# A change to a kernel

A Trainium2 kernel in raw Bass. Each change is traced through the code before it is run; then its result is given, and at the end why.

## The inputs

From the reference program:

~~~python
kernel_name = 'mk_adj_ffn_d1_adj_r2_1264e5'
_drawn_inputs = setup_inputs
def setup_inputs(seed: int=0):
    np.random.seed(seed)
    _w = jnp.asarray
    def _rec_inputs():
        import jax
        import jax.numpy as jnp
        _gk = jax.random.key(seed)
        x = -0.0002928 + 1 * jax.random.normal(jax.random.fold_in(_gk, 1), (4096, 256), jnp.float32)
        _w = (1.0 + jnp.arange(4096, dtype=jnp.float32)) ** (-0.5)
        _w = _w / _w.mean()
        _pij = jnp.clip(0.00390625 * _w[:, None] * _w[None, :], 0.0, 1.0)
        _a = jax.random.uniform(jax.random.fold_in(_gk, 2), (4096, 4096)) < _pij
        _a = jnp.logical_or(_a, jnp.swapaxes(_a, -1, -2))
        _a = jnp.logical_or(_a, jnp.eye(4096, dtype=bool))
        _af = _a.astype(jnp.float32)
        _af = _af * jax.random.uniform(jax.random.fold_in(_gk, 3), (4096, 4096), jnp.float32, 0.05, 5.41998)
        adj = _af
        return (x, adj)
    x, adj = _rec_inputs()
    def _L0_gnn_setup():
        import jax, jax.numpy as jnp
        import numpy as np
        N = 4096
        D = 256
        EPS = 1e-12
        key = jax.random.key(seed)
        k1, k2 = jax.random.split(key)
        cur = jax.random.normal(k1, (N, D), dtype=jnp.float32)
        incidence_m = jax.random.normal(k2, (N, N), dtype=jnp.float32)
        return {'cur': cur, 'incidence_m': incidence_m}
    _L0_gnn_all = _L0_gnn_setup()
    _L0_gnn_in = {k: v for k, v in _L0_gnn_all.items() if k in ()}
    del _L0_gnn_all
    def _L0_ffn_setup():
        import jax, jax.numpy as jnp
        import numpy as np
        D = 256
        F = 1024
        E = 8
        K = 2
        B, S = (2, 2048)
        key = jax.random.key(seed)
        ks = jax.random.split(key, 8)
        sd = 1.0 / np.sqrt(D)
        sf = 1.0 / np.sqrt(F)
        return {'x': jax.random.normal(ks[0], (B, S, D), dtype=jnp.float32), 'router_w': jax.random.uniform(ks[1], (D, E), jnp.float32, -sd, sd), 'router_b': jax.random.uniform(ks[2], (E,), jnp.float32, -sd, sd), 'w1': jax.random.uniform(ks[3], (E, D, F), jnp.float32, -sd, sd), 'b1': jax.random.uniform(ks[4], (E, F), jnp.float32, -sd, sd), 'w2': jax.random.uniform(ks[5], (E, F, D), jnp.float32, -sf, sf), 'b2': jax.random.uniform(ks[6], (E, D), jnp.float32, -sf, sf)}
    _L0_ffn_all = _L0_ffn_setup()
    _L0_ffn_in = {k: v for k, v in _L0_ffn_all.items() if k in ('router_w', 'router_b', 'w1', 'b1', 'w2', 'b2')}
    del _L0_ffn_all
    return {'x': x, 'adj': adj, 'L0_ffn_router_w': _L0_ffn_in['router_w'], 'L0_ffn_router_b': _L0_ffn_in['router_b'], 'L0_ffn_w1': _L0_ffn_in['w1'], 'L0_ffn_b1': _L0_ffn_in['b1'], 'L0_ffn_w2': _L0_ffn_in['w2'], 'L0_ffn_b2': _L0_ffn_in['b2']}
def setup_inputs(seed=0):
    import zlib
    import numpy as np
    out = dict(_drawn_inputs(seed))
    spreads = {}
    factors = {'L0_ffn_b1': 5.751, 'L0_ffn_b2': 4.614}
    for name, (base, spread) in spreads.items():
        noise = np.random.default_rng([zlib.crc32(name.encode()), seed]).standard_normal(out[name].shape)
        drawn = base * np.exp(spread * noise) if base else spread * noise
        out[name] = jnp.asarray(drawn.astype(out[name].dtype))
    for name, factor in factors.items():
        out[name] = (out[name] * factor).astype(out[name].dtype)
    return out
~~~

## The kernel

This version passes the check below. Parts that the changes do not touch are left out, as marked.

~~~python
from contextlib import ExitStack
import concourse.bass as bass
from concourse import mybir
ALU = mybir.AluOpType
ACT = mybir.ActivationFunctionType
AX_X = mybir.AxisListType.X
F32 = mybir.dt.float32
F32R = mybir.dt.float32r
F16 = mybir.dt.float16
BF16 = mybir.dt.bfloat16
U8 = mybir.dt.uint8
I32 = mybir.dt.int32
U32 = mybir.dt.uint32
P = 128
# ... lines 15 to 24 left out
def is_static(v):
    return isinstance(v, int)
def wait(eng, semaphore, value):
    if is_static(value) and value <= 0:
        return
    eng.wait_ge(semaphore, value)
def gnn_moe_kernel(nc, x, adj, router_w, router_b, w1, b1, w2, b2, out):
    N, D = x.shape
    E, _, F = w1.shape
    DC = D // P
    JC = N // P
    NT = N // P
# ... lines 37 to 40 left out
    XCH = 4
    ctx = ExitStack()
    with ctx:
# ... lines 44 to 49 left out
        W = F * D // P
        WH = W // 2
        FC = F // P
        TT = 2 * P
        EXPERT_TILES = 2 * N // TT + E - 1
        FULL_TILES = 2 * N // TT
# ... lines 56 to 63 left out
        W_TOTAL = 2 * D - 2
        w_hl = nc.dram_tensor("split_weights", [E, 2, P, 2, W], F16, kind="Internal").ap()
        xtab = nc.dram_tensor("token_inputs", [N, D + 4], U32, kind="Internal").ap()
# ... lines 67 to 76 left out
        earlier = sb("earlier", [P, P], BF16)
# ... lines 78 to 100 left out
        c2 = sb("out_scale", [P, E], F32)
# ... lines 102 to 110 left out
        n_ended = sb("n_ended", [P, EXPERT_TILES], F32)
        hop = sb("hop", [P, EXPERT_TILES], F32)
        row_f = sb("row_f", [P, EXPERT_TILES], F32)
        tile_row = sb("tile_row", [P, EXPERT_TILES], I32)
        tile_expert = sb("tile_expert", [P, EXPERT_TILES], I32)
        full_row = sb("full_row", [P, EARLY], I32)
        full_expert = sb("full_expert", [P, EARLY], I32)
        tiles_used = sb("tiles_used", [P, 1], I32)
        tok = sb("tok", [P, 4, 2, D], F32)
# ... lines 120 to 124 left out
        xhl = sb("xhl", [P, 2, 2, D], F16)
# ... lines 126 to 158 left out
        cur = sb("cur", [P, JC, 2, D], F32R, st2)
        cur32 = cur[:, :, :, :].bitcast(F32)
        with ExitStack() as st1:
            cur_f = sb("cur_f", [P, 2, XCH, D], F32, st1)
# ... lines 163 to 166 left out
        with ExitStack() as st1:
            x_in = sb("x_in", [P, 4, XCH, D], F32, st1)
# ... lines 169 to 171 left out
        acc_ps = ps("acc_ps", [P, 2, 2 * D], F32, st2)
# ... lines 173 to 175 left out
        ID, FIRST, GAP = D, D + 1, D + 1 + E
# ... lines 177 to 183 left out
        pool_waited, act_waited = sem("pool_waited"), sem("act_waited")
# ... lines 185 to 192 left out
        x2_ready, x2_stats, x2_moments, sd_ready, rstd_ready = (
            sem("x2_ready"), sem("x2_stats"), sem("x2_moments"), sem("sd_ready"), sem("rstd_ready"))
# ... lines 195 to 207 left out
        b2_all = sb("b2_all", [P, E, D], F32)
# ... lines 209 to 212 left out
        h_hl = [h_hl0, h_hl1]
        y_odd = sb("y_odd", [P, 2, D], F32)
# ... lines 215 to 222 left out
        wrap, which_run = runs_of(112, EXPERT_TILES), runs_of(152, EXPERT_TILES)
        ended = runs_of(256, EXPERT_TILES * 2 * E).rearrange("p (s e) -> p s e", e=2 * E)
        hops = runs_of(1024, EXPERT_TILES * 2 * E).rearrange("p (s e) -> p s e", e=2 * E)
        gap_exp = sb("gap_exp", [P, 2, 2], F32)
        gate_den = sb("gate_den", [P, 2, 2], F32)
        gate_num = sb("gate_num", [P, 2, 2], F32)
        h_ps = ps("h_ps", [P, FC, TT], F32)
        y_ps = ps("y_ps", [P, 2, 2, D], F32)
# ... lines 231 to 247 left out
        product2, y1_ready, y_ready, scattered = sem("product2"), sem("y1_ready"), sem("y_ready"), sem("scattered")
        def spread(ap, shape):
            return ap.broadcast_to(shape)
        def parts(t, u, h):
            if is_static(t) and t >= LATE:
                return pay_last[:, t - LATE, :].bitcast(F16)[:, h * D:(h + 1) * D]
# ... lines 254 to 260 left out
        def late_slot(s):
            return 4 + s % 4 if s < FULL_TILES + 4 else s % 4
        def experts_looped(eng, step, after=None):
            always = lambda s: ExitStack()
            for s in range(XS):
                step(s, s, always, full_expert)
                if after is not None:
                    after(s)
            with eng.Fori(2, EARLY // 4) as i:
                for u in range(4):
                    step(i * 4 + u, 4 + u, always, full_expert)
            eng.wait_ge(routed, 1)
            with eng.Fori(EARLY // 4, FULL_TILES // 4) as i:
                for u in range(4):
                    step(i * 4 + u, 4 + u, always, tile_expert)
            used = eng.value_load(tiles_used[0:1, 0:1], min_val=FULL_TILES, max_val=EXPERT_TILES)
            asked = lambda s: eng.If(used > s) if s >= FULL_TILES else ExitStack()
            for s in range(FULL_TILES, EXPERT_TILES):
                step(s, late_slot(s), asked, tile_expert)
            return asked
# ... lines 281 to 283 left out
        def arrived(sp, e):
            sp.wait_ge(w_arrived[e % 2], 16 * ((e + 1) // 2))
            sp.sem_inc(w_resident, 1)
        def take(sp, s, r, rows_of):
            if not is_static(s) or XS <= s < FULL_TILES + 4:
                sp.wait_ge(product1, (s - 3) * (FC // 2))
                sp.sem_inc(sp_waited, 1)
                sp.wait_ge(scattered, (s - 3) * 32)
                sp.sem_inc(sp_waited, 1)
            row = sp.value_load(rows_of[0:1, bass.ds(s, 1)], min_val=0, max_val=TABLE_END)
            for h in range(2):
                sp.dma_start_transpose(x_t[:, r, :, h * P:(h + 1) * P], xs[bass.ds(row + h * P, P), 0:D].bitcast(F16)
                                       ).then_inc(x_landed[r], 16)
            sp.dma_start(meta[:, r, :, :], xs[bass.ds(row, TT), D:D + 2 + E].rearrange("(h p) c -> p h c", p=P)
                         ).then_inc(meta_landed[r], 16)
        def sp_experts(sp):
# ... lines 300 to 303 left out
            sp.sem_inc(w_resident, 1)
# ... lines 305 to 311 left out
            sp.dma_start(b2_all[:].rearrange("p e d -> p (e d)"),
                         b2.rearrange("(o e) d -> o (e d)", o=1).broadcast_to([P, E * D])).then_inc(b2_loaded, 16)
# ... lines 314 to 328 left out
            with sp.Fori(EARLY // 4, FULL_TILES // 4) as i:
                for u in range(4):
                    take(sp, i * 4 + u, 4 + u, tile_row)
            for s in range(FULL_TILES, EXPERT_TILES):
                take(sp, s, late_slot(s), tile_row)
            for s in range(FULL_TILES, EXPERT_TILES):
# ... lines 335 to 337 left out
        def clear_end(eng, e):
            end = eng.value_load(base_i[0:1, e:e + 1], min_val=0, max_val=TABLE_END)
            eng.dma_start(xs[bass.ds(end, TT), :].rearrange("(h p) c -> p h c", p=P), pad_rows[:]).then_inc(pads_written, 16)
        def tiles_of(counts, n):
            return spread(counts.rearrange("p (o e) -> p o e", o=1), [1, n, counts.shape[1]])
        def lanes_of(n, m):
            return spread(lanes[0:1, 0:n].rearrange("p (j o) -> p j o", o=1), [1, n, m])
        def dve_full_tiles(dve, part):
            V = nc.vector
            one = slice(0, 1)
            if part == 0:
# ... lines 349 to 355 left out
                V.tensor_tensor_scan(tile_end[one], ones_row[one, 0:E], n_tiles_i[one], 0.0, ALU.mult, ALU.add).then_inc(full_table, 1)
                V.tensor_scalar(skip[one], n_tiles_i[one], -float(TT), float(REGION), ALU.mult, ALU.add).then_inc(full_table, 1)
            if part == 1:
# ... lines 359 to 361 left out
                V.tensor_tensor(full_hops[one], full_ended[one], tiles_of(skip[one], EARLY), ALU.mult).then_inc(full_table, 1)
                V.tensor_reduce(n_ended[one, 0:EARLY], full_ended[one], AX_X, ALU.add).then_inc(full_table, 1)
            if part == 2:
                dve.wait_ge(full_table, 8)
                V.tensor_reduce(hop[one, 0:EARLY], full_hops[one], AX_X, ALU.add).then_inc(full_table, 1)
                V.tensor_scalar(full_expert[one], n_ended[one, 0:EARLY], float(E - 1), None, ALU.min).then_inc(full_table, 1)
                dve.wait_ge(full_table, 9)
                V.scalar_tensor_tensor(row_f[one, 0:EARLY], lanes[one, 0:EARLY], float(TT), hop[one, 0:EARLY], ALU.mult, ALU.add
# ... lines 370 to 372 left out
        def dve_scales(dve):
# ... lines 374 to 376 left out
            V.scalar_tensor_tensor(bound[:], w_norm[:, 0, :], float(D) ** 0.5, b_norm[:], ALU.mult, ALU.add).then_inc(scale_steps, 1)
            dve.wait_ge(scale_steps, 1)
            V.tensor_scalar(bound_c[:], bound[:], TINY, 1.0 / H_TOP, ALU.max, ALU.mult).then_inc(scale_steps, 1)
            dve.wait_ge(scale_steps, 2)
            V.reciprocal(h_scale[:], bound_c[:]).then_inc(scale_steps, 1)
            dve.wait_ge(scale_steps, 3)
            V.scalar_tensor_tensor(ch[:], h_scale[:], 1.0 / (X_SCALE * W_TOP), w_norm[:, 0, :], ALU.mult, ALU.mult).then_inc(scaled, 1)
            V.tensor_tensor(b1s[:], b1t[:], spread(h_scale[:].rearrange("p (e o) -> p e o", o=1), [P, E, FC]), ALU.mult).then_inc(scaled, 1)
            V.scalar_tensor_tensor(c2[:], bound_c[:], 1.0 / W_TOP, w_norm[:, 1, :], ALU.mult, ALU.mult).then_inc(scaled, 1)
        def dve_tables(dve, part):
            V = nc.vector
            one = slice(0, 1)
            if part == 0:
                dve.wait_ge(rank_read, 2 * (NT // 4))
                dve.wait_ge(xnT_psum, NT)
                dve.wait_ge(xlo_ready, NT)
                for b in range(2):
                    dve.wait_ge(x2_stored[b], 16 * (NT // 2))
                V.tensor_copy(base_i[:], base[:]).then_inc(bases_ready, 1)
                V.tensor_tensor(n_tok[one], base[one], region[one], ALU.subtract).then_inc(table, 1)
                V.memset(run_row[one], float(TABLE_END)).then_inc(table, 1)
                V.tensor_copy(runs[one, 0:E], n_tiles_i[one]).then_inc(table, 1)
                dve.wait_ge(table, 3)
                V.tensor_scalar(run_pad[one], n_tok[one], float(TT - 1), None, ALU.add).then_inc(table, 1)
                V.tensor_copy(run_row[one, 0:E], region[one]).then_inc(table, 1)
                V.scalar_tensor_tensor(run_row[one, E:2 * E], runs[one, 0:E], float(TT), region[one], ALU.mult, ALU.add).then_inc(table, 1)
                dve.wait_ge(table, 6)
                V.tensor_scalar(run_all[one], run_pad[one], 8, None, ALU.arith_shift_right).then_inc(table, 1)
                V.tensor_tensor(run_step[one], run_row[one, 1:2 * E + 1], run_row[one, 0:2 * E], ALU.subtract).then_inc(table, 1)
                dve.wait_ge(table, 8)
                V.tensor_tensor(runs[one, E:2 * E], run_all[one], runs[one, 0:E], ALU.subtract).then_inc(table, 1)
                dve.wait_ge(table, 9)
                V.tensor_tensor_scan(run_end[one], ones_row[one, 0:2 * E], runs[one], 0.0, ALU.mult, ALU.add).then_inc(table, 1)
                V.scalar_tensor_tensor(run_skip[one], runs[one], -float(TT), run_step[one], ALU.mult, ALU.add).then_inc(table, 1)
                dve.wait_ge(table, 11)
                V.tensor_tensor(ended[one], tiles_of(run_end[one], EXPERT_TILES), lanes_of(EXPERT_TILES, 2 * E), ALU.is_le
                                ).then_inc(table, 1)
            if part == 1:
                dve.wait_ge(table, 12)
                V.tensor_tensor(hops[one], ended[one], tiles_of(run_skip[one], EXPERT_TILES), ALU.mult).then_inc(table, 1)
                V.tensor_reduce(n_ended[one], ended[one], AX_X, ALU.add).then_inc(table, 1)
                dve.wait_ge(table, 14)
                V.tensor_reduce(hop[one], hops[one], AX_X, ALU.add).then_inc(table, 1)
                V.tensor_scalar(wrap[one], n_ended[one], float(E), -float(E), ALU.is_ge, ALU.mult).then_inc(table, 1)
                dve.wait_ge(table, 16)
                V.tensor_tensor(which_run[one], n_ended[one], wrap[one], ALU.add).then_inc(table, 1)
                V.scalar_tensor_tensor(row_f[one], lanes[one, 0:EXPERT_TILES], float(TT), hop[one], ALU.mult, ALU.add).then_inc(table, 1)
                dve.wait_ge(table, 18)
                V.tensor_scalar(tile_expert[one], which_run[one], float(E - 1), None, ALU.min).then_inc(table, 1)
                V.tensor_copy(tiles_used[one], run_end[one, 2 * E - 1:2 * E]).then_inc(table, 1)
                dve.wait_ge(table, 20)
                V.tensor_scalar(tile_row[one], row_f[one], float(TABLE_END), None, ALU.min).then_inc(routed, 1)
        def tile_e(eng, s, experts_of):
            return eng.value_load(experts_of[0:1, bass.ds(s, 1)], min_val=0, max_val=E - 1)
        def landed(s, r):
            if is_static(s):
                return 64 if s >= FULL_TILES + 4 else 32 * max(1, s // 4)
            return (s - (r - 4)) * 8
        def meta_came(s, r):
            if is_static(s):
                return 32 if s >= FULL_TILES + 4 else 16 * max(1, s // 4)
            return (s - (r - 4)) * 4
        def pe_experts(pe, after_first, after_second):
            pe.wait_ge(full_routed, 1)
            def first_product(s, r, experts_of):
                e = tile_e(pe, s, experts_of)
                pe.wait_ge(w_resident, e + 1)
                pe.wait_ge(x_landed[r], landed(s, r))
                for f in range(FC):
                    if f % 2 == 0:
                        wait(pe, relu_ready, (s - 1) * FC + f + 2)
                    o = h_ps[:, f, :]
                    n = 0
                    for wh, xh in ((0, 0), (0, 1), (1, 0)):
                        for c in range(DC):
                            m = nc.tensor.matmul(o, w_res[:, bass.ds(e, 1), 0, wh, c * F + f * P:c * F + (f + 1) * P
                                                          ].rearrange("p o f -> p (o f)"),
                                                 x_t[:, r, xh * DC + c, :], start=(n == 0), stop=(n == 3 * DC - 1))
                            n += 1
                    if f % 2 == 1:
# ... lines 457 to 477 stand in the diff
                        second_product(s - 2, r % 2, experts_of)
                    if is_static(s):
                        after_second(s - 2)
                with has(s):
                    first_product(s, r, experts_of)
            has = experts_looped(pe, step, after_first)
            for s in (EXPERT_TILES - 2, EXPERT_TILES - 1):
                with has(s):
                    second_product(s, s % 2, tile_expert)
        def act_experts(act, after):
            act.wait_ge(full_routed, 1)
            act.wait_ge(scaled, 3)
            act.wait_ge(w_parted, 4 * E - 2)
            def shares(s, r):
                act.wait_ge(meta_landed[r], meta_came(s, r))
                wait(act, gate_steps, (s - 1) * 3)
                nc.scalar.activation(gap_exp[:, r % 2, :], meta[:, r, :, E + 1].bitcast(F32), ACT.Exp).then_inc(exp_ready, 1)
            def hidden(s, u, part, experts_of):
                e = tile_e(act, s, experts_of)
                for f in range(part * FC // 2, (part + 1) * FC // 2):
                    if f % 2 == 0:
                        act.wait_ge(product1, s * (FC // 2) + f // 2 + 1)
                    if f % (FC // 2) == 0:
                        wait(act, h_lo_ready, (s - 1) * 2 + f // (FC // 2) + 1)
                    nc.scalar.activation(h_f[:, f, :], h_ps[:, f, :], ACT.Relu, bias=b1s[:, bass.ds(e, 1), f],
                                         scale=ch[:, bass.ds(e, 1)]).then_inc(relu_ready, 1)
# ... lines 504 to 510 stand in the diff
                        nc.scalar.activation(h_hl[u][:, 0, fs, :], h_f[:, fs, :], ACT.Copy).then_inc(h_hi_ready, 1)
            def step(s, r, has, experts_of):
                with has(s):
                    if is_static(s) and s == 2:
                        shares(0, 0)
                        shares(1, 1)
                    if not is_static(s) or s >= 2:
                        shares(s, r)
                    hidden(s, r % 2, 0, experts_of)
                    hidden(s, r % 2, 1, experts_of)
            experts_looped(act, step, after)
        def dve_experts(dve, after):
            V = nc.vector
            dve.wait_ge(full_routed, 1)
            def share(s, r, experts_of):
# ... lines 526 to 532 stand in the diff
                dve.wait_ge(gate_steps, s * 3 + 2)
                V.reciprocal(gate_den[:, u, :], gate_den[:, u, :]).then_inc(gate_steps, 1)
            def split_hidden(s, u):
                for h in range(2):
                    dve.wait_ge(h_hi_ready, s * 2 + h + 1)
                    fs = slice(h * FC // 2, (h + 1) * FC // 2)
# ... lines 539 to 558 stand in the diff
                    share(1, 1, experts_of)
                if not is_static(s) or s >= 2:
                    with has(s - 2):
                        combine(s - 2, r % 2, experts_of)
                with has(s):
                    if not is_static(s) or s >= 2:
                        share(s, r, experts_of)
                    split_hidden(s, r % 2)
            has = experts_looped(dve, step, after)
            for s in (EXPERT_TILES - 2, EXPERT_TILES - 1):
                with has(s):
                    combine(s, s % 2, tile_expert)
        def pool_experts(pool, after):
            pool.wait_ge(pads_cleared, 16)
            for b in range(2):
                pool.wait_ge(x2_stored[b], 16 * (NT // 2))
            def scatter(s, r):
# ... lines 576 to 594 stand in the diff
                for u in range(4):
                    step(4 * i + u, u, i)
            with eng.Fori(first, NT // 4 - last) as i:
                for u in range(4):
                    step(i * 4 + u, u, i)
            for i in range(NT // 4 - last, NT // 4):
                for u in range(4):
                    step(4 * i + u, u, i)
        @block.sync
        def _(sp):
            def load_x(c):
                if c >= 4:
                    sp.wait_ge(cur_hi_ready, c - 3)
                sp.dma_start(x_in[:, c % 4, :, :], x[c * XCH * P:(c + 1) * XCH * P, :].rearrange("(t p) d -> p t d", p=P)
                             ).then_inc(x_loaded[c % 4], 16)
            def load_adj(t, u):
                wait(sp, transposed, GROUPS * (t - RING) + GROUPS)
                sp.dma_start(adj_t[:, u, :], adj[bass.ds(t * P, P), :]).then_inc(adj_loaded[u], 16)
            def load_res(t, u):
                wait(sp, part_x_ready, t - 1)
                sp.dma_start(x_res[:, u % 2, :], x[bass.ds(t * P, P), :]).then_inc(res_loaded[u % 2], 16)
            def load_weights(e, which):
                n = e * 2 + which
                if is_static(n) and n == 0:
                    sp.wait_ge(cur_ready, NT // XCH)
                wait(sp, w_parted, (n - 2) * 2 + 2)
                x_e = expert_of(e)
                src = (w1[bass.ds(x_e, 1), :, :].rearrange("o (c p) f -> p (o c) f", p=P) if which == 0 else
                       w2[bass.ds(x_e, 1), :, :].rearrange("o (c p) d -> p (o c) d", p=P))
                sp.dma_start(w_in[:, which, :].rearrange("p (c f) -> p c f", c=DC if which == 0 else FC), src
                             ).then_inc(w_loaded[which], 16)
            def store_weights(e, which):
                sp.wait_ge(w_parted, (e * 2 + which) * 2 + 2)
                sp.dma_start(w_hl[bass.ds(expert_of(e), 1), which, :, :, :].rearrange("o p h w -> p (o h) w"), w_parts[:]
                             ).then_inc(w_stored, 16)
            def load_batch(i):
                for b in range(2):
                    sp.wait_ge(xhl_stored[b], i * 32)
                    sp.sem_inc(sp_waited, 1)
                if not is_static(i) or i >= 2:
                    sp.wait_ge(row_scattered, (i - 1) * 128)
                    sp.sem_inc(sp_waited, 1)
                if is_static(i) and i == 1:
                    sp.wait_ge(ids_stored, 16)
                sp.dma_start(pay[:, :, 0:D + 1], xtab[bass.ds((i - 1) * (BT * P), BT * P), 0:D + 1].rearrange("(t p) d -> p t d", p=P)
                             ).then_inc(pay_loaded, 16)
            def step(t, u, i):
                if not is_static(t) or t + 3 < NT:
                    load_adj(t + 3, (u + 3) % 4)
                load_res(t, u)
                if u % 2 == 0:
                    if not is_static(i) or i >= 1:
                        store_weights(i - 1, u // 2)
                    load_weights(i, u // 2)
                if u == 3 and (not is_static(i) or i >= 1):
                    load_batch(i)
                if is_static(t) and t >= NT - 2:
                    if t == NT - 1:
                        sp.wait_ge(full_routed, 1)
                        sp.wait_ge(row_scattered, (NT // 4 - 2) * 128)
                        sp.wait_ge(inc_ready, GROUPS * t)
                        for s in range(2):
                            take(sp, s, s, full_row)
                    sp.wait_ge(w_stored, 16 * 2 * (t - NT + 3))
                    sp.wait_ge(transposed, GROUPS * t)
                    load_expert(sp, t - NT + 3)
            for c in range(2):
                load_x(c)
            load_adj(0, 0)
            for c in range(2, NT // XCH):
                load_x(c)
            load_adj(1, 1)
            load_adj(2, 2)
            sp.wait_ge(constants_set, 11)
            sp.dma_start(out[N:PADS, :].rearrange("(h p) d -> p h d", p=P), pad_rows[:, :, 0:D].bitcast(F32)).then_inc(pads_cleared, 16)
            sp.dma_start(xs[TABLE_END:TABLE_END + TT, :].rearrange("(h p) c -> p h c", p=P), pad_rows[:]).then_inc(pads_written, 16)
            sp.dma_start(xtab[:, D:D + 2].rearrange("(t p) o -> p t o", p=P), tok_ids[:]).then_inc(ids_stored, 16)
            tiles_looped(sp, step, 2, 1)
            sp_experts(sp)
        def wait_apart(pool, semaphore, value):
            if is_static(value) and value <= 0:
                return
            pool.wait_ge(semaphore, value)
            pool.sem_inc(pool_waited, 1)
        @block.gpsimd
        def _(pool):
# ... lines 681 to 716 left out
            def epilogue(t, u):
                pool.wait_ge(part_ready, t + 1)
                wait(pool, res_loaded[u % 2], (t // 2 + 1) * 16 if is_static(t) else ((t - u % 2) * 8 + 16))
                nc.gpsimd.tensor_tensor(part[:, u % 2, :], part[:, u % 2, :], x_res[:, u % 2, :], ALU.add
# ... lines 721 to 725 left out
            def scatter_rows(b, n0, n1):
# ... lines 727 to 730 left out
                for n in range(n0, n1):
                    k, j = n // BT, n % BT
                    nc.gpsimd.indirect_dma_start(xs[:, :], bass.IndirectOffsetOnAxis(ap=slot_i[:, k, j:j + 1], axis=0),
                                                 pay[:, j, :], None).then_inc(row_scattered, 16)
            def scatter_last(n0, n1):
# ... lines 736 to 739 left out
                for n in range(n0, n1):
                    k, j = n // BT, n % BT
                    nc.gpsimd.indirect_dma_start(xs[:, :], bass.IndirectOffsetOnAxis(ap=slot_last[:, k, j:j + 1], axis=0),
                                                 pay_last[:, j, :], None).then_inc(row_scattered, 16)
            def step(t, u, i):
# ... lines 745 to 761 left out
            tiles_looped(pool, step, 2, 1)
            scatter_rows(NT // 4 - 2, 0, 8)
            low(NT - 1, 3)
            def after(s):
# ... lines 766 to 771 left out
            pool_experts(pool, after)
        @block.scalar
        def _(act):
# ... lines 775 to 805 left out
            def split_hi(t, u, g):
                act.wait_ge(transposed, t * GROUPS + g + 1)
                wait(act, multiplied, t * GROUPS + g - 1)
                nc.scalar.activation(inc_hi[:, g % 2, :], tr_ps[:, g % 2, :], ACT.Copy).then_inc(hi_ready, 1)
            def add_half(t, u):
# ... lines 811 to 813 left out
                nc.scalar.activation(part[:, b, :], acc_ps[:, b, D:2 * D], ACT.Copy, scale=rdeg[:, b:b + 1]
                                     ).then_inc(part_ready, 1)
            def root_variance(t, u):
                act.wait_ge(x2_moments, t + 1)
                wait(act, rstd_ready, t)
                nc.scalar.activation(sd_b[:], mom_b[:, 1:2], ACT.Sqrt, bias=eps_row[:, 0:1], scale=X_SCALE ** -2
                                     ).then_inc(sd_ready, 1)
            def high(t, u):
# ... lines 822 to 825 left out
                if not is_static(t) or 2 <= t < LATE:
                    wait(act, xhl_stored[b], (t - b) * 8)
                nc.scalar.activation(parts(t, u, 0), xn[:, b, :], ACT.Copy).then_inc(xhi_ready, 1)
            def copy_transposed(t):
                act.wait_ge(xnT_psum, t + 1)
                nc.scalar.activation(xnT[:].rearrange("p c t -> p (c t)"), ep_ps[:, 0:D], ACT.Copy
                                     ).then_inc(xnT_ready, 1)
            def store(t, u):
                b = u % 2
                act.wait_ge(x2_ready, t + 1)
                act.dma_start(out[bass.ds(t * P, P), :], x2[:, b, :]).then_inc(x2_stored[b], 16)
            def store_input(t, u):
                b = u % 2
                act.wait_ge(xlo_ready, t + 1)
                act.dma_start(xtab[bass.ds(t * P, P), 0:D], xhl[:, b, :, :].rearrange("p h d -> p (h d)").bitcast(U32)).then_inc(xhl_stored[b], 16)
            def square_weights(e, which, h):
                n = e * 2 + which
                if h == 0:
                    act.wait_ge(w_loaded[which], e * 16 + 16)
                    wait(act, w_total, n)
                wait(act, w_squared, n * 2 + h)
# ... lines 847 to 853 left out
            def high_weights(e, which, h):
# ... lines 855 to 858 left out
                elif h == 0:
                    wait(act, w_stored, n * 16)
# ... lines 861 to 899 left out
            def step(t, u, i):
# ... lines 901 to 934 left out
            tiles_looped(act, step, 1, 1)
            add_half(NT - 1, 3)
            high(NT - 2, 2)
            def after(s):
# ... lines 939 to 945 left out
            act_experts(act, after)
        @block.vector
        def _(dve):
# ... lines 949 to 960 left out
            def ln_norm(c):
                half = XCH // 2
# ... lines 963 to 967 left out
                nc.vector.scalar_tensor_tensor(nmr[:, c % 2, :], mom[:, c % 2, 0:half, 0], -1.0, rstd[:, c % 2, 0:half],
                                               ALU.mult, ALU.mult).then_inc(ln_scale, 1)
                for k in range(half, XCH):
                    nc.vector.tensor_scalar(cur_f[:, c % 2, k, :], x_in[:, c % 4, k, :], mom[:, c % 2, k, 0:1],
                                            rstd[:, c % 2, k:k + 1], ALU.subtract, ALU.mult).then_inc(cur_f_ready_dve, 1)
            def head_scale(t, u):
                b = u % 2
                dve.wait_ge(count_ready, (t + 1) * GROUPS)
                nc.vector.tensor_reduce(cnt[:, b:b + 1], cnt4[:, b, :], AX_X, ALU.add).then_inc(cnt_ready, 1)
# ... lines 977 to 980 left out
            def incidence(t, u, g):
# ... lines 982 to 984 left out
                nc.vector.scalar_tensor_tensor(a, mask[:, u % 2, g * GW:(g + 1) * GW], rinv[:, u % 2:u % 2 + 1], a,
                                               ALU.mult, ALU.add, accum_out=deg4[:, u % 2, g:g + 1]).then_inc(inc_ready, 1)
            def degree(t, u):
                b = u % 2
                dve.wait_ge(inc_ready, (t + 1) * GROUPS)
                nc.vector.tensor_reduce(deg[:, b:b + 1], deg4[:, b, :], AX_X, ALU.add).then_inc(deg_ready, 1)
# ... lines 991 to 998 left out
            def residual(t, u):
                b = u % 2
                dve.wait_ge(part_x_ready, t + 1)
                if not is_static(t) or t >= 2:
                    wait(dve, x2_stored[b], (t - b) * 8)
                nc.vector.scalar_tensor_tensor(x2[:, b, :], acc_ps[:, b, 0:D], rdeg[:, b:b + 1], part[:, b, :],
                                               ALU.mult, ALU.add).then_inc(x2_ready, 1)
            def row_stats(t, u):
                dve.wait_ge(x2_ready, t + 1)
                wait(dve, x2_moments, t)
# ... lines 1009 to 1011 left out
            def norm_scale(t):
                dve.wait_ge(sd_ready, t + 1)
                wait(dve, xn_ready, t)
                nc.vector.reciprocal(rstd_b[:], sd_b[:]).then_inc(rstd_ready, 1)
            def normalise(t, u):
                b = u % 2
                dve.wait_ge(rstd_ready, t + 1)
                wait(dve, xnT_psum, t - 1)
                wait(dve, xlo_ready, t - 1)
                nc.vector.tensor_scalar(xn[:, b, :], x2[:, b, :], mom_b[:, 0:1], rstd_b[:, 0:1], ALU.subtract, ALU.mult
                                        ).then_inc(xn_ready, 1)
            def weight_scale(e, which):
                n = e * 2 + which
                dve.wait_ge(w_rooted, n + 1)
                nc.vector.tensor_scalar(w_norm[:, which, bass.ds(expert_of(e), 1)], w_root[:], TINY, None, ALU.max).then_inc(w_norm_ready, 1)
                nc.vector.tensor_scalar(w_cut[:], w_root[:], TINY, 1.0 / W_TOP, ALU.max, ALU.mult).then_inc(w_cut_ready, 1)
                dve.wait_ge(w_cut_ready, n + 1)
                nc.vector.reciprocal(w_scale[:], w_cut[:]).then_inc(w_scale_ready, 1)
            def scale_weights(e, which, h):
                dve.wait_ge(w_scale_ready, e * 2 + which + 1)
                cols = w_in[:, which, h * WH:(h + 1) * WH]
                nc.vector.tensor_scalar(cols, cols, w_scale[:, 0:1], None, ALU.mult).then_inc(w_scaled, 1)
            def router(t, u):
# ... lines 1035 to 1037 left out
                nc.vector.scalar_tensor_tensor(logits[:, u % BT, :], lg_ps[:, 0:E], 1.0 / X_SCALE, rb[:], ALU.mult, ALU.add
# ... lines 1039 to 1046 left out
            nc.vector.tensor_tensor(b1_sq[:], b1t[:], b1t[:], ALU.mult).then_inc(b1_squared, 1)
            dve.wait_ge(b1_squared, 2)
            nc.vector.tensor_reduce(b1_sum[:], b1_sq[:], AX_X, ALU.add).then_inc(b1_squared, 1)
# ... lines 1050 to 1057 left out
            def over(ap, n):
                return spread(ap.rearrange("p (t o) -> p t o", o=1), [P, n, E])
            def best_first(js, front, r):
# ... lines 1061 to 1065 left out
                nc.vector.tensor_tensor(ranked[:, js, :], equal[:, js, :], spread(order_e[:].rearrange("p (o e) -> p o e", o=1), [P, n, E]),
                                        ALU.mult).then_inc(route, 1)
            def take_first(js, front, r):
# ... lines 1069 to 1075 left out
                nc.vector.scalar_tensor_tensor(rest[:, js, :], front[:, :, FIRST:FIRST + E], -3.0e38, logits[:, js, :], ALU.mult, ALU.add
                                               ).then_inc(route, 1)
            def best_second(js, front, r):
# ... lines 1079 to 1086 left out
                nc.vector.tensor_tensor(ranked[:, js, :], equal[:, js, :], spread(order_e[:].rearrange("p (o e) -> p o e", o=1), [P, n, E]),
                                        ALU.mult).then_inc(route, 1)
            def take_second(js, front, both, r):
# ... lines 1090 to 1095 left out
                nc.vector.tensor_tensor(both[:, n:2 * n, :], front[:, :, FIRST:FIRST + E], second[:, js, :], ALU.add
                                        ).then_inc(either_ready, 1)
            def find_places(js, front, ranks, slots, b):
# ... lines 1099 to 1101 left out
                wait(dve, rank_read, b * 2)
                got = ranks.rearrange("p (t e) -> p t e", e=E)
                nc.vector.tensor_tensor(place[:, js, :], got[:, 0:n, :], spread(base[:].rearrange("p (o e) -> p o e", o=1), [P, n, E]), ALU.add
                                        ).then_inc(rank_read, 1)
                dve.wait_ge(rank_read, b * 2 + 1)
                nc.vector.tensor_tensor(base[:], base[:], ranks[:, n * E:(n + 1) * E], ALU.add).then_inc(rank_read, 1)
                nc.vector.tensor_tensor(picked[:, 0, js, :], front[:, :, FIRST:FIRST + E], place[:, js, :], ALU.mult).then_inc(route, 1)
                nc.vector.tensor_tensor(picked[:, 1, js, :], second[:, js, :], place[:, js, :], ALU.mult).then_inc(route, 1)
                dve.wait_ge(route, r + 13)
                nc.vector.tensor_reduce(slot[:, :, js], picked[:, :, js, :], AX_X, ALU.add).then_inc(route, 1)
# ... lines 1112 to 1114 left out
            ep_ranks = ep_ps[:, D:D + (BT + 1) * E]
# ... lines 1116 to 1137 left out
            def step(t, u, i):
# ... lines 1139 to 1199 left out
            tiles_looped(dve, step, 2, 1)
# ... lines 1201 to 1207 left out
            def after(s):
# ... lines 1209 to 1227 left out
            dve_experts(dve, after)
        @block.tensor
        def _(pe):
# ... lines 1231 to 1236 left out
            def transposes(t, u, g):
                wait(pe, inc_ready, t * GROUPS + g + 1)
                wait(pe, lo_ready, t * GROUPS + g - 1)
# ... lines 1240 to 1243 left out
            def products(t, u, g):
                wait(pe, lo_ready, t * GROUPS + g + 1)
                if is_static(t) and t == 0:
                    pe.wait_ge(cur_ready, (g + 1) * GJ // XCH)
                if g == 0:
                    wait(pe, x2_ready, t - 1)
                acc = acc_ps[:, u % 2, :]
                for j in range(GJ):
# ... lines 1252 to 1256 left out
                    def with_lo():
                        return nc.tensor.matmul(acc[:, 0:D], inc_lo[:, g % 2, j * P:(j + 1) * P], cur[:, jc, 0, :],
# ... lines 1259 to 1266 left out
            def epilogue_transpose(t, u):
                pe.wait_ge(xn_ready, t + 1)
                wait(pe, xnT_ready, t)
# ... lines 1270 to 1272 left out
            def epilogue_logits(t, u):
# ... lines 1274 to 1276 left out
                wait(pe, logits_ready, t)
# ... lines 1278 to 1284 left out
            def row_ranks(out, chosen, n, b):
                wait(pe, either_ready, b + 1)
# ... lines 1287 to 1292 left out
            def step(t, u, i):
                for g in range(GROUPS):
# ... lines 1295 to 1304 left out
                    if g == 1 and (not is_static(t) or t >= 2):
                        if u % 2 == 0:
                            wait(pe, xnT_ready, t - 2)
# ... lines 1308 to 1313 left out
                    if g == 3 and not (is_static(i) and i == 0):
                        if u == 3:
                            row_ranks(ep_ps[:, D:D + (BT + 1) * E], either, BT, i - 1)
                    products(t, u, g)
            tiles_looped(pe, step, 2, 1)
            def after_first(s):
# ... lines 1320 to 1326 left out
                if s == 4:
                    row_ranks(ep_ps[:, D:D + (BT + 1) * E], either, BT, NT // 4 - 1)
# ... lines 1329 to 1348 left out
~~~

## The check

Each version is built for the chip and then run in the instruction-level simulator with its race detector on. The run must end, and the outputs must be finite and agree with the reference within bounds. A version can fail by a data race, a semaphore race, a deadlock, NaN or inf, wrong values, a read of memory that it has not written, or a refusal by the build. The simulator fills memory that was never written with NaN and refuses most reads of bytes that still belong to an earlier tile.

## Change 1, to the kernel above

~~~diff
--- before.py
+++ after.py
@@ -457,21 +457,21 @@
                         m.then_inc(product1, 1)
             def second_product(s, u, experts_of):
                 e = tile_e(pe, s, experts_of)
-                if is_static(s) and s < 2:
-                    pe.wait_ge(x2_ready, NT - 1 + s)
+                if is_static(s) and s == 0:
+                    pe.wait_ge(x2_ready, NT)
                 if is_static(s) and s == 0:
                     pe.wait_ge(w_parted, 4 * E)
                 pe.wait_ge(h_lo_ready, s * 2 + 2)
-                wait(pe, y1_ready, s - 1)
                 for half in range(2):
+                    wait(pe, y1_ready, (s - 1) * 2 + half + 1)
                     n = 0
                     for f in range(FC):
                         for hh, wh in ((0, 0), (1, 0), (0, 1)):
-                            m = nc.tensor.matmul(y_ps[:, u, half, :], h_hl[u][:, hh, f, half * P:(half + 1) * P],
+                            m = nc.tensor.matmul(y_ps[:, half, u, :], h_hl[u][:, hh, f, half * P:(half + 1) * P],
                                                  w_res[:, bass.ds(e, 1), 1, wh, f * D:(f + 1) * D].rearrange("p o d -> p (o d)"),
                                                  start=(n == 0), stop=(n == 3 * FC - 1))
                             n += 1
-                m.then_inc(product2, 1)
+                    m.then_inc(product2, 1)
             def step(s, r, has, experts_of):
                 if not is_static(s) or s >= 2:
                     with has(s - 2):
@@ -504,7 +504,7 @@
                     if f % (FC // 2) == FC // 2 - 1:
                         act.wait_ge(relu_ready, s * FC + f + 1)
                         if f < FC // 2:
-                            wait(act, product2, s - 1)
+                            wait(act, product2, (s - 1) * 2)
                             if is_static(s) and s == 1:
                                 act.wait_ge(w_parted, 4 * E)
                         fs = slice(f + 1 - FC // 2, f + 1)
@@ -526,7 +526,7 @@
                 u = r % 2
                 e = tile_e(dve, s, experts_of)
                 dve.wait_ge(exp_ready, s + 1)
-                wait(dve, y_ready, s - 1)
+                wait(dve, y_ready, (s - 1) * 2)
                 V.tensor_scalar(gate_den[:, u, :], gap_exp[:, u, :], 1.0, None, ALU.add).then_inc(gate_steps, 1)
                 V.tensor_tensor(gate_num[:, u, :].rearrange("p (h o) -> p h o", o=1), meta[:, r, :, :].bitcast(F32)[:, :, bass.ds(e + 1, 1)],
                                 gap_exp[:, u, :].rearrange("p (h o) -> p h o", o=1), ALU.max).then_inc(gate_steps, 1)
@@ -539,20 +539,19 @@
                     V.tensor_tensor(h_hl[u][:, 1, fs, :], h_f[:, fs, :], h_hl[u][:, 0, fs, :], ALU.subtract).then_inc(h_lo_ready, 1)
             def combine(s, u, experts_of):
                 e = tile_e(dve, s, experts_of)
-                dve.wait_ge(product2, s + 1)
                 if is_static(s) and s == 0:
                     dve.wait_ge(b2_loaded, 16)
                     for b in range(2):
                         dve.wait_ge(xhl_stored[b], 16 * (LATE // 2))
                 wait(dve, scattered, (s - 1) * 32)
-                V.scalar_tensor_tensor(y[u], y_ps[:, u, :, :], c2[:, bass.ds(e, 1)],
-                                       spread(b2_all[:, bass.ds(e, 1), :], [P, 2, D]), ALU.mult, ALU.add).then_inc(y1_ready, 1)
-                dve.wait_ge(y1_ready, s + 1)
                 dve.wait_ge(gate_steps, s * 3 + 3)
                 for half in range(2):
-                    m = V.tensor_scalar(y[u][:, half, :], y[u][:, half, :], gate_den[:, u, half:half + 1], gate_num[:, u, half:half + 1],
-                                        ALU.mult, ALU.mult)
-                m.then_inc(y_ready, 1)
+                    dve.wait_ge(product2, s * 2 + half + 1)
+                    V.scalar_tensor_tensor(y[u][:, half, :], y_ps[:, half, u, :], c2[:, bass.ds(e, 1)],
+                                           b2_all[:, bass.ds(e, 1), :].rearrange("p o d -> p (o d)"), ALU.mult, ALU.add).then_inc(y1_ready, 1)
+                    dve.wait_ge(y1_ready, s * 2 + half + 1)
+                    V.tensor_scalar(y[u][:, half, :], y[u][:, half, :], gate_den[:, u, half:half + 1], gate_num[:, u, half:half + 1],
+                                    ALU.mult, ALU.mult).then_inc(y_ready, 1)
             def step(s, r, has, experts_of):
                 if is_static(s) and s == 2:
                     share(0, 0, experts_of)
@@ -576,19 +575,16 @@
                 u = r % 2
                 wait_apart(pool, meta_landed[r], meta_came(s, r))
                 wait_apart(pool, scattered, s * 32)
-                wait_apart(pool, y_ready, s + 1)
                 for half in range(2):
+                    wait_apart(pool, y_ready, s * 2 + half + 1)
                     nc.gpsimd.indirect_dma_start(out[:, :], bass.IndirectOffsetOnAxis(ap=meta[:, r, half, 0:1], axis=0),
                                                  y[u][:, half, :], None, compute_op=ALU.add).then_inc(scattered, 16)
             def step(s, r, has, experts_of):
                 with has(s):
                     scatter(s, r)
-            has = experts_looped(pool, step, after)
-            pool.wait_ge(scattered, FULL_TILES * 32)
-            for s in range(FULL_TILES, EXPERT_TILES):
-                with has(s):
-                    pool.wait_ge(scattered, (s + 1) * 32)
-                    pool.sem_inc(pool_waited, 1)
+            experts_looped(pool, step, after)
+            used = pool.value_load(tiles_used[0:1, 0:1], min_val=FULL_TILES, max_val=EXPERT_TILES)
+            wait_apart(pool, scattered, used * 32)
         block = ctx.enter_context(nc.Block())
         def tiles_looped(eng, step, first, last):
             for i in range(first):
~~~

### Trace

1. Hunks in order.
   - `second_product`: the `x2_ready` wait becomes NT at s=0 only. The `y1_ready` wait moves inside `half`, with value (s-1)*2+half+1. The output becomes `y_ps[:, half, u, :]`. `product2` rises once per half.
   - ACT `hidden`: the wait becomes `product2` >= (s-1)*2.
   - DVE `share`: the wait becomes `y_ready` >= (s-1)*2.
   - `combine`: scale-and-bias and gate are done per half, with `y1_ready` and `y_ready` twice per tile. The `gate_steps` wait comes first.
   - Pool `scatter`: the `y_ready` wait is per half. The conditional tail becomes `used = pool.value_load(...)` and one wait at `used * 32`.

2. PSUM geometry. `y_ps` is [P, 2, 2, D] F32 with D=256, so one first index holds 2*256*4 = 2048 bytes, one bank. Before, the bank was u; now it is half, and u picks columns 0-255 or 256-511. Does `start=(n == 0)` damage a sum that is still open? The Trainium skill's PSUM page says the flag clears written-bits, not data, over the whole bank. Each half runs FC*3 = 24 matmuls to its stop before the next half, so no two groups in a bank are open together. The other u's columns hold finished data only. Closed.

3. Bank conflicts between the PE and the DVE. Adjacent tiles now share both banks, so tile s half 0 may not write while tile s-1 half 0 is read.
   - s=0: the values are -1 and 0, and both are skipped.
   - s=1: half 0 needs 1, half 1 needs 2. `combine(0)` makes `y1_ready` 1 after reading bank 0 and 2 after bank 1.
   - s=10: 19 and 20. `combine(9)` half 0 brings the count from 18 to 19 and half 1 to 20.
   - s=38, if used: 75 and 76.

   In the other direction, `combine(s)` half 0 waits `product2` >= 2s+1, which the last matmul of that half gives, so the PE may be writing bank 1 while the DVE reads bank 0. Those are different banks. The increments sit on the reading and writing instructions themselves, which the PSUM page requires. Closed by `wait(pe, y1_ready, (s - 1) * 2 + half + 1)`.

4. Does the tighter wait make a cycle? The PE runs `second_product(s)` in its step s+2 and now needs `combine(s-1)`, where it formerly needed s-2. The DVE reaches `combine(s-1)` in step s+1, before that step's `share` and `split_hidden`. By then it has done `split_hidden(s)`, fed by `first_product(s)` in PE step s. `combine(s-1)` needs `product2` 2s, from PE step s+1, plus `scattered` (s-2)*32, from `scatter(s-3)` and earlier. Nothing there needs PE step s+2. For s=10: `combine(9)` in DVE step 11, `product2` 20 from PE step 11, `scattered` 256 from tiles 0..7. Within a tile, the PE writes half 1 without needing this tile's half 0 to be read. No cycle.

5. First use of the banks. The old waits were NT-1 at s=0 and NT at s=1, one bank each, matching `acc_ps[:, b, ...]`, whose last tiles NT-2 and NT-1 use b=0 and b=1. Now s=0 writes both banks, and NT covers `residual(NT-1)`. The ACT reads of columns D:2D in `add_half` precede `part_ready`. The Pool's `epilogue` waits for that, and `residual` waits `part_x_ready`, so those reads are covered too.

   Can asking for NT at PE step 2 rather than 3 hang? It would if the DVE ran `residual(NT-1)` only after `combine(0)`. That call is in left-out lines. The printed order gives some bound: ACT runs `add_half(NT-1, 3)` before the expert steps, and the PE issues `row_ranks` for the last batch at `s == 4`. That needs the whole chain of statistics, root, normalise, transpose, logits and selection after that residual. A placement before DVE step 2 suits this, but the exact line is not visible. No printed line shows a cycle.

6. `h_hl` reuse on ACT. Writing `h_hl[u]` for s requires tile s-2's matmuls to be finished. Tiles 0..s-2 give 2(s-1) increments. s=2 waits 2, s=10 waits 18, s=38 waits 74. The DVE write of the low part follows `h_hi_ready`, so it inherits the order. Closed.

7. Gates. `share(s)` overwrites `gate_den[:, u]`, last read by `combine(s-2)`. The needed count is 2(s-1): s=2 needs 2, and `combine(0)` runs just before `share(2)` in the DVE step. In `combine`, `gate_steps` s*3+3 is asked before the products; `share(s)` came two steps earlier, except that shares 0 and 1 run at the head of step 2. Met in each case.

8. `combine` operands. Output `y[u][:, half, :]`, input 0 `y_ps[:, half, u, :]`, and input 1 the rearranged `b2_all` slice are all [P, 256]. `w_res` already uses the same rearrangement with a dynamic one-element slice. Only one tensor input is in PSUM, which the PSUM page allows. The in-place multiply reads what the previous DVE instruction wrote, and the VectorE page says program order is not enough there. `dve.wait_ge(y1_ready, s * 2 + half + 1)` stands between them: s=0 gives 1 then 2, s=38 gives 77 then 78. The `b2_loaded` and `xhl_stored` waits still precede the first write.

9. Scatter. Half 0 waits 2s+1 and half 1 waits 2s+2, each raised by the final multiply of that half. Could the DVE overwrite bytes the DMA is reading? Half 1's writes do not touch half 0's columns. For tile s+2, the DVE waits `scattered` (s+1)*32, which includes both 16s of tile s. Is `scattered` ambiguous with two DMAs in flight? `scatter(s)` begins by waiting s*32, so every threshold is a full total of all DMAs issued before it. Both halves could already overlap in the passing version; the two use separate `meta` index columns, and the diff leaves those indices alone.

10. The tail. `tiles_used` is written by the DVE before `routed`: its copy raises `table` to 20, which the DVE waits for before `tile_row` raises `routed`. The Pool waited on `routed` inside `experts_looped`, so the new load is ordered. Tiles run when `used > s`, so exactly `used` tiles scatter, 32 each: used=32 waits 1024, used=39 waits 1248. `wait_apart` sends a non-static value to `wait_ge`, as loop expressions already do. The removed waits covered only the same totals.

11. Skipped tiles: `asked(s)` guards the expert steps of the PE, ACT, the DVE and the Pool, and the used tiles form a prefix, so the doubled counts stay aligned across these engines. `product2`, `y1_ready` and `y_ready` are consistent at every printed use.

12. Weighing. The riskiest new access is the PE writing bank `half` for tile s beside the DVE's read of the same bank for tile s-1; the per-half `y1_ready` wait closes it. The remaining doubt is the hidden position of the last residual against the earlier `x2_ready` wait, which would be a hang. The printed lines point to a pass.

Verdict before the run: it passes the check (chance of passing: 86 in 100).

### Result

The version passed the check. It also gave the right result on a Trainium2 chip.

## Why change 1 passed

A near version failed with a data race:

~~~text
PsumBankConflict: PSUM bank conflict (core 0): DVE READ(y_ps) and the earlier PE WRITE(y_ps) both use PSUM bank 5, partitions 0-31, and nothing orders them: the earlier instruction is PE instruction #3493 and engine DVE is only synchronized with PE instructions through #3469.
Prior Instruction I-11321 :  PE Matmult out=[dt.float32@y_ps_set+768:[[1024, 128], [1, 256]]] in=[dt.float16@w_resident_set:R[PE_tmp_11295][[65536, 128], [1, 256]], dt.float16@h_hl1_set+1920:[[4096, 128], [1, 128]]] start_tensor_calc=False stop_tensor_calc=True tile_size=(128, 128) tile_position=(0, 0)  update:S[product2]++1
[cut]
~~~

From that version to this one:

~~~diff
--- before.py
+++ after.py
@@ -458,15 +458,15 @@
             def second_product(s, u, experts_of):
                 e = tile_e(pe, s, experts_of)
-                if is_static(s) and s < 2:
-                    pe.wait_ge(x2_ready, NT - 1 + s)
+                if is_static(s) and s == 0:
+                    pe.wait_ge(x2_ready, NT)
                 if is_static(s) and s == 0:
                     pe.wait_ge(w_parted, 4 * E)
                 pe.wait_ge(h_lo_ready, s * 2 + 2)
-                wait(pe, y1_ready, (s - 1) * 2)
                 for half in range(2):
+                    wait(pe, y1_ready, (s - 1) * 2 + half + 1)
                     n = 0
                     for f in range(FC):
                         for hh, wh in ((0, 0), (1, 0), (0, 1)):
-                            m = nc.tensor.matmul(y_ps[:, u, half, :], h_hl[u][:, hh, f, half * P:(half + 1) * P],
+                            m = nc.tensor.matmul(y_ps[:, half, u, :], h_hl[u][:, hh, f, half * P:(half + 1) * P],
                                                  w_res[:, bass.ds(e, 1), 1, wh, f * D:(f + 1) * D].rearrange("p o d -> p (o d)"),
                                                  start=(n == 0), stop=(n == 3 * FC - 1))
@@ -548,5 +548,5 @@
                 for half in range(2):
                     dve.wait_ge(product2, s * 2 + half + 1)
-                    V.scalar_tensor_tensor(y[u][:, half, :], y_ps[:, u, half, :], c2[:, bass.ds(e, 1)],
+                    V.scalar_tensor_tensor(y[u][:, half, :], y_ps[:, half, u, :], c2[:, bass.ds(e, 1)],
                                            b2_all[:, bass.ds(e, 1), :].rearrange("p o d -> p (o d)"), ALU.mult, ALU.add).then_inc(y1_ready, 1)
                     dve.wait_ge(y1_ready, s * 2 + half + 1)
~~~

The weakest place is the new overlap: `dve.wait_ge(product2, s * 2 + half + 1)` lets the DVE read half 0 of tile s while the PE writes half 1. The rule, from the Trainium skill's PSUM page, is that two engines may not touch one bank and quadrant at once, even at disjoint columns. The message enforces the same rule.

`y_ps[:, half, u, :]` keeps it: a first index spans 2*256*4 = 2048 bytes, one bank, so the halves lie in different banks. Tiles s-1 and s then share both banks, and `wait(pe, y1_ready, (s - 1) * 2 + half + 1)` holds the PE until that half of tile s-1 has been read.

The near version had per-half `product2` but `y_ps[:, u, half, :]`, with both halves in bank u. The message's write at `+768` is 512+256: u=1, half=1. Its stationary operand at `h_hl1_set+1920` is 7*256+128, the last f of half 1. The part of the message shown prints no reading instruction, but its counts place the read: the DVE is synchronized through #3469, and 3493 - 3469 = 24 = FC*3, one half's matmuls, so it had waited for the last matmul of half 0. In the printed code only `combine` reads `y_ps` on the DVE, so the reader is its half 0 of the same tile, released by half 0's `product2`. The near version's PE wait `(s - 1) * 2` covered tiles up to s-2 only, enough for reuse of bank u but not for this. The kernel before the change was safe because `m.then_inc(product2, 1)` came once, after both halves, and `combine` waited for `s + 1`.

The trace in hindsight. Steps 2 and 3 decided it: one bank per half, then the per-half counts in both directions, `y1_ready` in one and `product2` in the other; the near version's conflict is the one that step 3 closes with "Those are different banks." Step 5 rested on left-out lines for where `residual(NT-1)` is called, and inferred from matching shapes that `y_ps` lies over `acc_ps`. The simulator pass settles that the earlier NT wait does not hang there. The separately reported correct chip run shows completion on those inputs; it does not prove every schedule.

To carry over. When a PSUM result is handed over in halves to let its reader start early, check that the halves lie in different banks or quadrants, and that the next writer of each half's bank and quadrant waits for that half's own read rather than for an older tile's.
